# A change to a kernel

A Trainium2 kernel in raw Bass. Each change is traced through the code before it is run; then its result is given, and at the end why.

## The inputs

From the reference program:

~~~python
kernel_name = 'mk_lm_tower_d2_tok_ids256_r4_7c9a2e'
~~~

The reference program's inputs, by name, type and shape:

~~~text
x: int32 [64, 256]
L0_tok_emb_table: float32 [256, 64]
L0_tok_W1: float32 [64, 128]
L0_tok_b1: float32 [64]
L0_tok_W2: float32 [64, 64]
L0_tok_b2: float32 [64]
L0_tok_gamma: float32 [64]
L0_tok_beta: float32 [64]
L0_attn_x_mix: float32 [6, 64]
L0_attn_W_r: float32 [64, 64]
L0_attn_W_k: float32 [64, 64]
L0_attn_W_v: float32 [64, 64]
L0_attn_W_o: float32 [64, 64]
L0_attn_A_w: float32 [64, 64]
L0_attn_B_w: float32 [64, 64]
L0_attn_b_w: float32 [64]
L0_attn_A_a: float32 [64, 64]
L0_attn_B_a: float32 [64, 64]
L0_attn_b_a: float32 [64]
L0_attn_A_g: float32 [64, 128]
L0_attn_B_g: float32 [128, 64]
L0_attn_k_k: float32 [64]
L0_attn_k_a: float32 [64]
L0_attn_r_k: float32 [64]
L0_attn_gn_w: float32 [64]
L0_attn_gn_b: float32 [64]
L0_ffn_gamma: float32 [64]
L0_ffn_beta: float32 [64]
L0_ffn_Wr: float32 [64, 8]
L0_ffn_br: float32 [8]
L0_ffn_W1: float32 [8, 64, 128]
L0_ffn_b1: float32 [8, 128]
L0_ffn_W2: float32 [8, 128, 64]
L0_ffn_b2: float32 [8, 64]
L1_attn_qkv_w: float32 [64, 192]
L1_attn_qkv_b: float32 [192]
L1_attn_proj_w: float32 [64, 64]
L1_attn_proj_b: float32 [64]
L1_ffn_W_gat: float32 [64, 16]
L1_ffn_att_src: float32 [4, 4]
L1_ffn_att_dst: float32 [4, 4]
L1_ffn_b_gat: float32 [16]
L1_ffn_ln_gamma: float32 [16]
L1_ffn_ln_beta: float32 [16]
L1_ffn_W1: float32 [4, 64, 128]
L1_ffn_b1: float32 [4, 128]
L1_ffn_W2: float32 [4, 128, 64]
L1_ffn_b2: float32 [4, 64]
L1_ffn_edge_index: int32 [2, 262144]
~~~

## The kernel

This version passes the check below. Parts that the changes do not touch are left out, as marked.

~~~python
from contextlib import ExitStack
import numpy as np
import concourse.bass as bass
from concourse import mybir
ALU=mybir.AluOpType; ACT=mybir.ActivationFunctionType; AX=mybir.AxisListType
F32=mybir.dt.float32; I32=mybir.dt.int32; U32=mybir.dt.uint32; BF16=mybir.dt.bfloat16
P=128; D=64; M=16384; NT=M//P; EPS=1e-5
HALVES=[(0,slice(0,D)),(1,slice(D,P))]
GI=16
AI=32
T=256; C=64; NC=T//C; LANES=2; ITERS=64//2//LANES
DECAY=-0.6065306597126334
# ... lines 13 to 20 left out
RC=EC
CW=64; NCH=RC//CW; NB=3; FPC=2
OOB=float(1<<20)
BIG=1e30
# ... lines 25 to 30 stand in the diff
def merge_at(j,half):
    start=sum(14+i for i in range(1,j))
    return (start+1+(half*(1+j)))%2
def network():
    steps=[("x",1<<b,1<<lv if lv<LOC else 0) for lv in range(1,LOC+1) for b in range(lv-1,-1,-1)]
# ... lines 36 to 39 left out
def prog(nc, x, embT_d, w1T_d, tb1_d, w2T_d, rows_d, proj_d, wv_d, ag_d, lora_d, bg_d, wo_d, cols_d,
         gam_d, wr_d, br_d, w1_d, b1_d, w2_d, b2_d, qkv_d, proj1_d, wg_d, att_d, lw1_d, lb1_d, lw2_d, lb2_d, fin_d, edges, out):
    with ExitStack() as ctx:
        sb=lambda n,s,d=F32: ctx.enter_context(nc.sbuf_tensor(n,s,d))
        pt=lambda n,s,d=F32: ctx.enter_context(nc.psum_tensor(n,s,d))
        sem=lambda n: ctx.enter_context(nc.semaphore(n))
# ... lines 46 to 49 left out
        H=sb("h_res",[P,NT,D]); ident=sb("ident",[P,P]); ones_f=sb("ones_f",[P,P])
        A0=0; C0=12164; D0=31620; TOTAL=42300; S0=TOTAL-2*RC
        arena=sb("arena",[P,TOTAL])
        def bump(off,end):
            at=[off]
            def take(shape,dt=F32):
                n=int(np.prod(shape)); n=n if dt!=BF16 else (n+1)//2
                v=arena[:,at[0]:at[0]+n]; at[0]+=n
                assert at[0]<=end,(at[0],end)
                if dt!=F32: v=v.bitcast(dt)
                if len(shape)==2: v=v.rearrange("p (a b) -> p a b",b=shape[1])
                if len(shape)==3: v=v.rearrange("p (a b c) -> p a b c",b=shape[1],c=shape[2])
                return v
            take.at=at
            return take
        PS=[pt(f"bank{k}",[P,512]) for k in range(8)]
        zero_b=sb("zero_b",[P,P],BF16); rowp_f=sb("rowp_f",[P,1]); rowp_i=sb("rowp_i",[P,1],I32); rowbase=sb("rowbase",[P,1])
        sgn_i=sb("sign_bits",[P,8],I32); sgn=sb("signs",[P,8]); sgm=sb("sign_changes",[P,8])
        thr=sb("node_thresholds",[P,NT],I32); frow=sb("row_firsts_all",[P,P]); piv=sb("pivots",[P,RC//64]); prevk=sb("previous_row_last",[P,1])
        r1=sb("search_a",[P,NT]); r2=sb("search_b",[P,NT]); r3=sb("search_c",[P,NT]); idx1=sb("pivot_row_idx",[P,NT],I32); idx2=sb("key_block_idx",[P,NT],I32)
        endp=sb("end_pos",[P,NT]); startp=sb("start_pos",[P,NT]); none_=sb("no_edges",[P,NT]); sidx=sb("start_idx",[P,NT],I32); eidx=sb("end_idx",[P,NT],I32)
        zrow=sb("zero_word",[1,1]); rowk=sb("row_flags",[P,8]); rowi=sb("row_ints",[P,8],I32); fidx=sb("first_end_idx",[P,1],I32); didx=sb("first_dst_idx",[P,1],I32)
# ... lines 72 to 78 stand in the diff
        s_sd=sem("sort_block_ready"); s_st=sem("sort_block_stored"); s_sl=sem("sort_block_loaded")
        s_ks=sem("keys_stored"); s_fr=sem("row_firsts_loaded"); s_i2=sem("search_indices_ready"); s_l2=sem("pivots_gathered"); s_l3=sem("blocks_gathered")
        s_eps=sem("end_positions_ready"); s_ep=sem("end_positions_stored"); s_epl=sem("start_positions_loaded"); s_zf=sem("zeros_for_terms_ready"); s_zs=sem("terms_zeroed")
# ... lines 82 to 88 stand in the diff
        vraw=front([D]); vx=front([D]); vs=front([D])
        graw=front([2,P]); gx=front([2,P]); gsf=front([2,P])
# ... lines 91 to 99 left out
        s_tv=sem("table_variance")
        early=bump(front.at[0],S0); dst_i=early([EC],I32); src_i=early([EC],I32)
        L=[]
        for l in range(LANES):
            B=Lane(PS[4*l:4*l+4],sem(f"pe_step_{l}"),sem(f"act_step_{l}"),sem(f"dve_step_{l}"),1); L.append(B)
            B.ld=sem(f"tokens_loaded_{l}"); B.tk=front([512],I32)
# ... lines 106 to 115 left out
        s_w=sem("weights_loaded"); s_c=sem("masks_ready"); s_cb=sem("masks_copied"); s_prep=sem("weights_ready");
        s_t=sem("table_matmul"); s_ta=sem("table_act"); s_tt=sem("table_ready"); s_out=sem("out_stored"); s_z=sem("zeros_ready"); s_g=sem("pool_chain")
        col=lambda n: cols[:,COLS.index(n):COLS.index(n)+1]
        STEPS=dict(pe=PE_STEPS,act=ACT_STEPS,dve=DVE_STEPS)
        def mk(eng,me):
            def wait(l,i,*names):
                for e,st,sm in (("pe",PE_STEPS,L[l].pe),("act",ACT_STEPS,L[l].act),("dve",DVE_STEPS,L[l].dve)):
                    at=[st.index(nm.split(":")[1]) for nm in names if nm.split(":")[0]==e]
                    if at: eng.wait_ge(sm,i*len(st)+max(at)+(2 if e=="dve" else 1))
# ... lines 125 to 128 left out
        s_mc=sem("layer_masks_ready")
        con=bump(D0+4400,S0)
        fgam=con([2]); fwr=con([8]); fbr=con([8]); fw1=con([8,P]); fb1=con([8]); fw2=con([8,D]); fb2=con([D]); i2=con([D])
        con2=bump(D0+5130,S0)
# ... lines 133 to 139 stand in the diff
        s_la=sem("norm_to_act"); s_lb=sem("norm_from_act"); s_lc=sem("norm_log")
        def lanes(pref,n,banks,first=0):
            return [Lane(PS[l*banks:(l+1)*banks],sem(f"{pref}_pe_{l}"),sem(f"{pref}_act_{l}"),sem(f"{pref}_dve_{l}"),first) for l in range(n)]
        big=bump(A0,C0); xTa=big([NT//2,P]); sel=big([8,P])
        take=bump(C0+8192,D0)
        GC=NT//2; lgs=take([GC,8]); t8=take([GC,8]); q0=take([GC,8]); q1=take([GC,8]); lg2=take([GC,8])
        m1=take([GC]); m2=take([GC]); i1=take([GC]); dd0=take([GC]); w12=take([2,GC]); iom=take([8]); pm_i=take([1],I32); pm=take([1])
        wfa=take([NT+4,8]); gT=take([8,512])
        FL=[]
        for l in range(2):
            B=Lane(PS[4*l:4*l+4],None,None,None,0); FL.append(B)
            B.hT=big([2,512]); B.hS=take([2,512]); B.oT=take([512])
            B.h,B.g,B.y,B.bk=(sem(f"ffn0_{n}_{l}") for n in ("hidden","gates_spread","summed","turned_back"))
            B.ge,B.ev,B.mu,B.ha=(sem(f"ffn0_{n}_{l}") for n in ("gelu","sum_copied","gated","added"))
        s_xn=sem("ffn0_norm_half"); s_xt=sem("ffn0_turned"); s_xs=sem("ffn0_turned_copied"); s_lg=sem("ffn0_logits"); s_gd=sem("ffn0_gate_difference"); s_gt=sem("ffn0_gate_tanh")
        s_gw=sem("ffn0_gates"); s_wt=sem("ffn0_gates_turned"); s_ws=sem("ffn0_gates_copied"); s_fc=sem("ffn0_constants"); NK=NT//8
# ... lines 156 to 165 left out
        s_xst=[sem("xT_stored_0"),sem("xT_stored_1")]; s_tst=[sem("table_stored_0"),sem("table_stored_1")]
        s_xld=[sem("xT_loaded_0"),sem("xT_loaded_1")]; s_yst=[[sem(f"y{q}_stored_{l}") for l in range(2)] for q in range(2)]
        s_fw=sem("layer0_weights_loaded"); s_w2=sem("layer1_weights_loaded"); s_one=sem("ones_rows_ready")
# ... lines 169 to 172 left out
        def ended(eng,L,steps,iters):
            for B in L:
                for e,sm in (("pe",B.pe),("act",B.act),("dve",B.dve)):
# ... lines 176 to 189 stand in the diff
        s_fin=sem("final_rows_loaded"); s_ya=sem("y_added")
        block=ctx.enter_context(nc.Block())
        keys2=keys_d.rearrange("(p c) -> p c",p=P); keysb=keys_d.rearrange("(b k) -> b k",k=64)
        sort2=sort_d.rearrange("(p c) -> p c",p=P); sortx=sort_d.rearrange("(p q l) -> q p l",p=P,q=P)
        sums3=sums_d.rearrange("(p c) f -> p c f",p=P)
        x4=xTd.rearrange("(n p) t -> p n t",p=D); y4=yd.rearrange("(n p) (q f) -> p n q f",p=P,q=2)
        @block.sync
        def _(sp):
            sp.dma_start(dst_i, edges[1].rearrange("(p c) -> p c",p=P)).then_inc(s_ld,16)
            sp.dma_start(src_i, edges[0].rearrange("(p c) -> p c",p=P)).then_inc(s_ld,16)
            sp.dma_start(fin[:,:,:],fin_d).then_inc(s_fin,16)
# ... lines 201 to 215 left out
            with nc.allow_non_contiguous_dma(reason="one word per row"):
                sp.dma_start(first_d.unsqueeze(1),piv[:,0:1]).then_inc(s_ks,16)
            sp.dma_start(ep_d[0:1].unsqueeze(0),zrow[:,:]).then_inc(s_ep,16)
            sp.wait_ge(s_ks,48)
            sp.dma_start(frow[:,:],first_d.unsqueeze(0).broadcast_to((P,P))).then_inc(s_fr,16)
            with nc.allow_non_contiguous_dma(reason="one word per row"):
                sp.dma_start(prevk[1:P,:],keys2[0:P-1,RC-1:RC]).then_inc(s_fr,16)
# ... lines 223 to 225 left out
            for dst,src in [(fgam,gam_d),(fwr,wr_d),(fbr,br_d),(fw1,w1_d),(fb1,b1_d),(fw2,w2_d)]+[(fb2[32*k:32*k+8],b2_d) for k in range(4)]:
                sp.dma_start(dst,src).then_inc(s_fw,16)
            for B in FL: sp.wait_ge(B.ha,NK); sp.wait_ge(B.y,8*NK)
            for dst,src in [(aw[0:D+1],qkv_d),(ap[0:D+1],proj1_d),(gw[0:D],wg_d),(gatt,att_d),(lw1[0:D],lw1_d),(lb1,lb1_d),(lw2,lw2_d),(lb2,lb2_d)]:
                sp.dma_start(dst,src).then_inc(s_w2,16)
            sp.wait_ge(s_eps,1)
            with nc.allow_non_contiguous_dma(reason="node order"):
                sp.dma_start(ep_d[1:M+1].rearrange("(t q) -> q t",q=P),endp[:,:]).then_inc(s_ep,16)
# ... lines 234 to 236 left out
            t4=tbl.rearrange("(n p) f -> p n f",p=P)
            sp.wait_ge(s_zf,1)
            sp.dma_start(ad_e.rearrange("(p a b) f -> p a (b f)",p=P,a=16),zfill.unsqueeze(1).broadcast_to((P,16,512))).then_inc(s_zs,16)
            with sp.Fori(0,GI) as i:
                for l in range(2):
                    need(sp,GL[l],G_STEPS,i,"act:xTs")
                    sp.dma_start(x4[:,bass.ds(i*2+l,1),:],GL[l].xT[0:D].unsqueeze(1)).then_inc(s_xst[l],16)
                    need(sp,GL[l],G_STEPS,i,"dve:rd")
                    sp.dma_start(t4[:,bass.ds((i*2+l)*4,4),:],nodeG[:,bass.ds((i*2+l)*4,4),:]).then_inc(s_tst[l],16)
            ended(sp,GL,G_STEPS,GI)
            for l in range(2): sp.wait_ge(s_xst[l],16*GI); sp.wait_ge(s_tst[l],16*GI)
            def y_load(i):
                for l in range(2):
                    if i: need(sp,YL[l],Y_STEPS,i-1,"pe:h3")
                    sp.dma_start(YL[l].xT[0:D].unsqueeze(1),x4[:,i*2+l:i*2+l+1,:]).then_inc(s_xld[l],16)
# ... lines 252 to 257 left out
            sp.wait_ge(s_ads,16*NT)
# ... lines 259 to 268 left out
            def y_in(i,first):
                for b in range(2):
                    if not first: sp.wait_ge(s_yu,2*i+b-1)
                    sp.dma_start(yb[b],yv[:,bass.ds((i*2+b)*8,8),:]).then_inc(s_yl[b],16)
# ... lines 273 to 281 stand in the diff
            def lk(ins):
                n[0]+=1; ins.then_inc(s_g,1); pool.wait_ge(s_g,n[0])
            lk(G.iota(rowp_i[:,:], pattern=[[0,1]], base=0, channel_multiplier=1))
            lk(G.iota(sgn_i[:,:], pattern=[[0,8]], base=0, channel_multiplier=1))
            lk(G.iota(thr[:,:], pattern=[[P,NT]], base=1, channel_multiplier=1))
            lk(G.memset(zrow[:,:],0.0)); lk(G.memset(prevk[:,:],0.0))
            G.memset(zero_b[:,:],0.0).then_inc(s_const,1)
# ... lines 289 to 291 left out
            G.memset(ones_f[:,:],1.0).then_inc(s_mc,1)
            pool.wait_ge(s_mc,1)
            lk(G.memset(raw[:,:,:],0.0))
            lk(G.memset(graw[:,:,:],0.0)); lk(G.memset(wo[:,:,:],0.0)); G.memset(lora[:,:,:],0.0).then_inc(s_z,1)
# ... lines 296 to 306 left out
            lk(G.iota(jb_i[:,:],pattern=[[1,4],[0,16]],base=0,channel_multiplier=0))
            G.iota(pb_i[:,:],pattern=[[0,1]],base=0,channel_multiplier=1).then_inc(s_c,1)
            pool.wait_ge(s_c,1)
            for l in range(LANES): pool.wait_ge(L[l].ld,16*(ITERS+1))
            for l in range(LANES): pool.wait_ge(L[l].dve,ITERS*len(DVE_STEPS)+1); pool.wait_ge(L[l].pe,ITERS*len(PE_STEPS)); pool.wait_ge(L[l].act,ITERS*len(ACT_STEPS))
# ... lines 312 to 321 stand in the diff
                    need(pool,GL[l],G_STEPS,i,"dve:rd")
                    for t in range((i*2+l)*4,(i*2+l)*4+4):
                        G.indirect_dma_start(out=ad_e,out_offset=bass.IndirectOffsetOnAxis(ap=sidx[:,t:t+1],axis=0),
                            in_=nodeG[:,t,20:24],in_offset=None,bounds_check=NE-1,oob_is_err=False).then_inc(s_ads,16)
            ended(pool,GL,G_STEPS,GI)
            for l in range(2): pool.wait_ge(s_tst[l],16*GI)
            G.indirect_dma_start(out=dst0,out_offset=None,in_=tbl,in_offset=bass.IndirectOffsetOnAxis(ap=didx[:,0:1],axis=0)).then_inc(s_d0,16)
            for j in range(NCH):
                if j>=NB: pool.wait_ge(s_sst[j%NB],16*(j//NB))
                for c in range(CW):
                    G.indirect_dma_start(out=rch[:,j%NB,c,:],out_offset=None,in_=tbl,
                        in_offset=bass.IndirectOffsetOnAxis(ap=gidx[:,j*CW+c:j*CW+c+1],axis=0)).then_inc(s_gat[j%NB],16)
            for k in range(NB): pool.wait_ge(s_sst[k],16*len(range(k,NCH,NB)))
            G.indirect_dma_start(out=fixr,out_offset=None,in_=sums_d,in_offset=bass.IndirectOffsetOnAxis(ap=fidx[:,0:1],axis=0)).then_inc(s_fg,16)
            pool.wait_ge(s_fw2,1)
# ... lines 337 to 343 stand in the diff
            ps0=L[0].ps
            pe.wait_ge(s_w,16*16)
# ... lines 346 to 353 left out
            def it(i):
# ... lines 355 to 400 left out
                def each(o,a,b,l,B):
# ... lines 402 to 537 left out
            def turned(g):
                pe.wait_ge(s_xn,g//8+1)
# ... lines 540 to 565 left out
            def spread(l,n):
                B=FL[l]; k=n//8; s=32*((k%2)*2+l)
                if n: pe.wait_ge(B.mu,n)
                mm(B.ps[2][:,:],sel[s:s+8,n%8,:],gT[s:s+8,k//2,:]).then_inc(B.g,1)
            def summed(l,n):
                B=FL[l]; e=n%8; k=n//8; s=32*((k%2)*2+l); o=HALVES[e%2][1]
                pe.wait_ge(B.mu,n+1)
# ... lines 573 to 592 left out
            for B in FL: pe.wait_ge(B.ha,NK); pe.wait_ge(B.ge,LAST); pe.wait_ge(B.mu,LAST)
# ... lines 594 to 660 left out
        def _(act):
            A=nc.scalar
            act.wait_ge(s_t,1)
            A.activation(hT[:,:],L[0].ps[0][0:D,0:256],ACT.Relu,bias=tb1[:,0:1]).then_inc(s_ta,1)
            for k in range(2):
                act.wait_ge(s_tv,k+1)
                A.activation(tst[:,0:2],tst[:,2:4],ACT.Ln).then_inc(s_ta,1)
                act.wait_ge(s_ta,2+2*k)
                A.activation(tst[:,0:2],tst[:,0:2],ACT.Exp,scale=-0.5).then_inc(s_ta,1)
# ... lines 670 to 672 left out
            for l in range(LANES): act.dma_start(L[l].tk[:,:],xr[l:l+1,:].broadcast_to((P,512))).then_inc(L[l].ld,16)
            def it(i):
# ... lines 675 to 679 left out
                for l in range(LANES):
                    wait(l,i,"dve:oneh")
                    act.dma_start(L[l].tk[:,:],xr[bass.ds((i+1)*LANES+l,1),:].broadcast_to((P,512))).then_inc(L[l].ld,16)
# ... lines 683 to 711 left out
                step(lambda B:A.activation(B.st[:,:,2],B.st[:,:,1],ACT.Ln,scale=1.0/D,bias=lnb[:,1:2]),"dve:var")
                step(lambda B:A.activation(B.st[:,:,3],B.st[:,:,2],ACT.Exp,scale=-0.5),"act:lnv")
                step(lambda B:A.copy(B.yT[:,:],B.ps[2][:,T:2*T]),"pe:yT")
            with act.Fori(0,ITERS) as i:
# ... lines 716 to 732 stand in the diff
                A.activation(xTa[:,4*g:4*g+4,:].rearrange("p u t -> p (u t)"),PS[g%2][:,:],ACT.Identity,scale=fgam[:,0:1],bias=fgam[:,1:2]).then_inc(s_xs,1)
            for c in range(2):
                act.wait_ge(s_gd,c+1)
                A.activation(dd0,dd0,ACT.Tanh,scale=0.5).then_inc(s_gt,1)
# ... lines 737 to 739 left out
            for n in range(8*NK):
                for B in FL:
                    act.wait_ge(B.h,n+1)
                    if n>=2: act.wait_ge(B.mu,n-1)
                    A.activation(B.hT[:,n%2,:],B.ps[n%2][:,:],ACT.Gelu,bias=fb1[:,n%8:n%8+1]).then_inc(B.ge,1)
                if n%8==0 and n or n==8*NK-1:
                    k=n//8-1 if n<8*NK-1 else NK-1
                    for B in FL:
                        act.wait_ge(B.y,8*k+8)
# ... lines 749 to 755 stand in the diff
                    for l,B in enumerate(AL):
                        need(act,B,A_STEPS,i,*names)
                        fn(B,l).then_inc(B.act,1)
                def xs(B,l):
                    return A.copy(B.xs.unsqueeze(1),xn[:,bass.ds(i*4+l,1),:])
# ... lines 761 to 764 left out
                step(q,"pe:qkv")
                step(lambda B,l:A.activation(B.E,B.E,ACT.Exp,scale=8**-0.5),"dve:sb")
# ... lines 767 to 773 stand in the diff
                        need(act,B,G_STEPS,i,*names)
                        fn(B,l).then_inc(B.act,1)
                step(lambda B,l:A.copy(B.xs,xn[:,bass.ds((i*2+l)*4,4),:]))
# ... lines 777 to 787 left out
            for j in range(NCH):
                for i in range(FPC*j,min(FPC*j+FPC,GI)):
                    for u in range(4):
                        for B in YL:
                            need(act,B,Y_STEPS,i,f"pe:h{u}")
                            A.activation(B.hT[:,u%2,:],B.ps[u%2][:,:],ACT.Gelu,bias=lb1[:,u:u+1]).then_inc(B.act,1)
                act.wait_ge(s_xa,j+1)
                A.activation(xe,xe,ACT.Exp).then_inc(s_xd,1)
            for k in range(2):
# ... lines 797 to 812 stand in the diff
            def lk(ins):
                n[0]+=1; ins.then_inc(s_v,1); dve.wait_ge(s_v,n[0])
            dve.wait_ge(s_const,1)
            V.tensor_copy(rowp_f[:,:],rowp_i[:,:])
# ... lines 817 to 857 left out
            def norm(dst,k):
                lk(V.tensor_reduce(tst[:,2:4],h0,AX.X,ALU.add))
                lk(V.tensor_scalar(tst[:,2:4],tst[:,2:4],1.0/D,None,ALU.mult))
                lk(V.tensor_tensor(dst,h0,tst[:,2:4].unsqueeze(2).broadcast_to((P,2,D)),ALU.subtract))
                lk(V.tensor_tensor(tm[:,:,:],dst,dst,ALU.mult))
                lk(V.tensor_reduce(tst[:,2:4],tm[:,:,:],AX.X,ALU.add))
                V.tensor_scalar(tst[:,2:4],tst[:,2:4],1.0/D,EPS,ALU.mult,ALU.add).then_inc(s_tv,1)
                dve.wait_ge(s_ta,3+2*k)
                lk(V.tensor_tensor(dst,dst,tst[:,0:2].unsqueeze(2).broadcast_to((P,2,D)),ALU.mult))
# ... lines 867 to 878 left out
            def exchange(d,up):
# ... lines 880 to 884 left out
                else:
                    x,y=(t.rearrange("p (g u b w d) -> p g u b w d",u=2,b=up//(2*d),w=2,d=d) for t in (x,y))
                    for u in range(2):
                        V.tensor_tensor(y[:,:,u,:,0,:],x[:,:,u,:,0,:],x[:,:,u,:,1,:],ALU.max if u else ALU.min)
                        last=V.tensor_tensor(y[:,:,u,:,1,:],x[:,:,u,:,0,:],x[:,:,u,:,1,:],ALU.min if u else ALU.max)
                    lk(last)
            def below(t0,n,w,keys,c,out):
                lk(V.tensor_tensor(c,keys,thf[:,t0:t0+n].unsqueeze(2).broadcast_to((P,n,w)),ALU.is_lt))
                lk(V.tensor_reduce(out[:,t0:t0+n],c,AX.X,ALU.add))
            def sort_step():
                k=at[0]; at[0]+=1
                if k<len(NET):
# ... lines 897 to 902 left out
                    else:
                        assert src[0]==merge_at((d+1)//2,(d+1)%2)
                        V.tensor_copy(rowbase[:,:],rowp_f[:,:]).then_inc(s_sd,1)
                        src[0]=1-src[0]
                elif k==len(NET):
                    assert src[0]==0
                    lk(V.tensor_copy(piv[:,:],K[0].rearrange("p (j k) -> p j k",k=64)[:,:,0]))
                    V.tensor_copy(rowbase[:,:],rowp_f[:,:]).then_inc(s_sd,1)
# ... lines 911 to 914 left out
                elif k==len(NET)+PASS+1:
                    lk(V.tensor_scalar(r1[:,:],r1[:,:],-1.0,0.0,ALU.add,ALU.max))
                    V.tensor_copy(idx1[:,:],r1[:,:]).then_inc(s_i2,1)
# ... lines 918 to 927 left out
            def it(i):
# ... lines 929 to 979 left out
                step(lambda B,l:V.tensor_tensor(H[:,bass.ds((i*LANES+l)*4,4),:].rearrange("p (h t) d -> p h t d",t=2),B.ps[0][:,T:2*T].rearrange("p (t h d) -> p h t d",t=2,h=2),B.h0[:,:,:].rearrange("p (h t) d -> p h t d",t=2),ALU.add),"pe:wo","act:h0s")
            for i in range(ITERS): it(i)
            while at[0]<SORT: sort_step()
# ... lines 983 to 1006 stand in the diff
            lk(V.tensor_scalar(pm_i,rowp_i[:,:],31,None,ALU.bitwise_and))
            lk(V.tensor_copy(pm,pm_i))
            lk(V.tensor_scalar(t8[:,0,:],iot[:,:],pm[:,0:1],None,ALU.is_equal))
            V.tensor_copy(sel,t8[:,0,:].unsqueeze(2).broadcast_to((P,8,P))).then_inc(s_fc,1)
# ... lines 1011 to 1013 left out
            for c in range(2):
# ... lines 1015 to 1024 left out
                V.tensor_tensor(dd0,m1,m2,ALU.subtract).then_inc(s_gd,1)
                dve.wait_ge(s_gt,c+1)
                V.tensor_scalar(w12[:,0,:],dd0,0.5,0.5,ALU.mult,ALU.add)
                lk(V.tensor_scalar(w12[:,1,:],dd0,-0.5,0.5,ALU.mult,ALU.add))
                V.tensor_tensor(q0,q0,g8(w12[:,0,:]),ALU.mult)
# ... lines 1030 to 1036 stand in the diff
                        dve.wait_ge(B.bk,k+1)
                        v=H[:,8*k:8*k+8,:].rearrange("p (u a) d -> p u a d",a=2)[:,:,l,:]
                        V.tensor_tensor(v,v,B.ps[3][:,0:256].rearrange("p (u d) -> p u d",u=4),ALU.add).then_inc(B.ha,1)
                    if x<8*NK:
                        dve.wait_ge(B.ge,x+1); dve.wait_ge(B.g,x+1)
# ... lines 1042 to 1049 stand in the diff
            V.tensor_scalar(hmask,iot[:,:],mkf[:,1:2],None,ALU.is_equal)
            V.tensor_scalar(vmask,iot[:,0:2],mkf[:,0:1],None,ALU.is_equal)
# ... lines 1052 to 1055 left out
            dve.wait_ge(s_w2,16*8)
            h8=lambda t: t.unsqueeze(2).broadcast_to((P,8,D))
# ... lines 1058 to 1077 stand in the diff
                    V.tensor_scalar(rowi[:,0:1],prevk[:,:].bitcast(I32),14,None,ALU.logical_shift_right)
                    V.tensor_scalar(didx[:,:],kd[:,0:1],16383,None,ALU.bitwise_and)
# ... lines 1080 to 1087 left out
                if i==31:
# ... lines 1089 to 1101 left out
                    V.tensor_copy(sidx[:,:],r2[:,:]).then_inc(s_gi,1)
                    dve.wait_ge(s_gi,1)
            for i in range(AI):
# ... lines 1105 to 1116 left out
                step(lambda B,l:V.tensor_reduce(B.rs,B.E,AX.X,ALU.add),"act:ex")
                step(lambda B,l:V.reciprocal(B.rs,B.rs),"dve:sm")
                step(lambda B,l:V.tensor_tensor(B.o.rearrange("p (h d) -> p h d",h=8),B.ps[0][:,384:448].rearrange("p (h d) -> p h d",h=8),B.rs.unsqueeze(2).broadcast_to((P,8,8)),ALU.mult),"pe:pv","dve:rc")
                def hh(B,l):
                    v=H[:,bass.ds(i*4+l,1),:]
# ... lines 1122 to 1128 stand in the diff
                    for l,B in enumerate(GL):
                        need(dve,B,G_STEPS,i,*names)
# ... lines 1131 to 1149 left out
            for j in range(NCH):
# ... lines 1151 to 1155 left out
                for f in range(4):
                    last=V.tensor_tensor_scan(adx[:,cs,f],cont[:,cs],adx[:,cs,f],0.0 if j==0 else adx[:,c0-1,f:f+1],ALU.mult,ALU.add)
# ... lines 1158 to 1162 left out
                for f in range(4):
                    last=V.tensor_tensor_scan(mm_[:,1:CW+1,f],neg[:,cs],ee[:,:,f],carry[:,1-b,20+f:21+f],ALU.add,ALU.max)
# ... lines 1165 to 1167 left out
                V.tensor_tensor(xe[:,0],xe[:,0],mm_[:,1:CW+1,:],ALU.subtract).then_inc(s_xa,1)
# ... lines 1169 to 1173 left out
                for f in range(20):
                    last=V.tensor_tensor_scan(R[:,:,f],xe[:,0,:,head(f)],R[:,:,f],carry[:,1-b,f:f+1],ALU.mult,ALU.add)
# ... lines 1176 to 1182 left out
            V.tensor_copy(rowx[:,2,:],rowk[:,6:7].broadcast_to((P,20))).then_inc(s_ct,1)
# ... lines 1184 to 1190 left out
            V.tensor_tensor(cT[0:20,3,:],cT[0:20,3,:],cM[0:20,1:P+1],ALU.subtract).then_inc(s_ca,1)
# ... lines 1192 to 1194 left out
            dve.wait_ge(s_cp,2); dve.wait_ge(s_fg,16)
# ... lines 1196 to 1200 left out
            V.tensor_tensor(fixw[:,1,:],crow[:,1,16:20],fixw[:,1,:],ALU.subtract).then_inc(s_ca,1)
            dve.wait_ge(s_ce,2)
            f4=lambda t: t.rearrange("p (g e) -> p g e",e=4); w4=lambda k: fixw[:,k,:].unsqueeze(2).broadcast_to((P,4,4))
            for k,t in ((0,fixr),(1,crow[:,0,:])):
                V.tensor_tensor(f4(t[:,0:16]),f4(t[:,0:16]),w4(k),ALU.mult)
                last=V.tensor_tensor(t[:,16:20],t[:,16:20],fixw[:,k,:],ALU.mult)
# ... lines 1207 to 1220 stand in the diff
                V.tensor_tensor(F.nx[:,1],esf[:,ts,:],F.den,ALU.subtract).then_inc(s_na,1)
                dve.wait_ge(s_na,g+1)
                dve.wait_ge(s_ne,g+1)
                V.tensor_tensor(F.den,E[:,:,16:20],F.nx[:,0],ALU.mult)
# ... lines 1225 to 1232 left out
                lk(V.scalar_tensor_tensor(out=F.agg,in0=c16(0),scalar=-1.0/16,in1=F.agg,op0=ALU.mult,op1=ALU.add))
                lk(V.tensor_tensor(F.asq,F.agg,F.agg,ALU.mult))
                V.tensor_reduce(F.st[:,1,:],F.asq,AX.X,ALU.add).then_inc(s_fv,1)
                dve.wait_ge(s_fr2,g+1)
# ... lines 1237 to 1269 stand in the diff
    import concourse.bacc as _bacc
    from concourse import mybir as _mybir
# ... lines 1272 to 1279 left out
    ins=dict(x=_np.concatenate([a['x'],_np.zeros((4,256),a['x'].dtype)]),embT=tok['emb_table'].T,w1T=tok['W1'][:,:64].T,tb1=c(tok['b1']),w2T=tok['W2'].T,
# ... lines 1281 to 1287 left out
        fin=rep(_np.stack([m['b_gat'],m['ln_gamma'],m['ln_beta']])),edges=m['edge_index'])
# ... lines 1289 to 1298 left out
~~~

## The check

Each version is built for the chip and then run in the instruction-level simulator with its race detector on. The run must end, and the outputs must be finite and agree with the reference within bounds. A version can fail by a data race, a semaphore race, a deadlock, NaN or inf, wrong values, a read of memory that it has not written, or a refusal by the build. The simulator fills memory that was never written with NaN and refuses most reads of bytes that still belong to an earlier tile.

## Change 1, to the kernel above

~~~diff
--- before.py
+++ after.py
@@ -25,6 +25,7 @@
 ROW=24
 KBIAS=0x20000000
 LOC=11; XL=7
+PIV0=2; PIVD=50; BLK0=(58,90); BLKD=(84,116)
 class Lane:
     def __init__(self,banks,pe,act,dve,first):
         self.ps=banks; self.pe=pe; self.act=act; self.dve=dve; self.first=first
@@ -72,7 +73,7 @@
         sorting=bump(S0,TOTAL); K=[sorting([RC]),sorting([RC])]
         late=bump(A0,C0); gidx=late([RC],I32); cont=late([RC]); neg=late([RC]); nodeG=late([NT,ROW]); esf=late([NT,4])
         rowx=late([3,20]); crow=late([2,20]); fixr=late([ROW]); fixw=late([2,4]); dst0=late([ROW]); cT=late([5,P]); cM=late([P+1]); cS=late([P+1]); zfill=bump(11400,C0)([512])
-        land2=bump(D0,TOTAL)([NT,32]); land3=bump(A0,C0)([NT,64]); same=bump(3*RC,C0)([RC])
+        land2=bump(D0,TOTAL)([NT,32]); land3=land2.rearrange("p t w -> p (t w)").rearrange("p (t w) -> p t w",w=64); same=bump(3*RC,C0)([RC])
         strm=bump(C0,D0); adx=strm([RC,4]); rch=strm([NB*CW,ROW]).rearrange("p (s c) f -> p s c f",s=NB)
         ee=strm([CW,4]); mm_=strm([CW+1,4]); xe=strm([2*CW,4]).rearrange("p (k c) f -> p k c f",k=2); carry=strm([2,ROW])
         s_ld=sem("edges_loaded"); s_const=sem("constants_ready"); s_v=sem("dve_step"); s_key=sem("keys_ready")
@@ -82,7 +83,7 @@
         s_gi=sem("gather_indices_ready"); s_ads=sem("dst_terms_scattered"); s_adl=sem("dst_terms_loaded"); s_d0=sem("first_dst_gathered")
         s_gat=[sem(f"gathered_{k}") for k in range(NB)]; s_sum=sem("sums_ready"); s_sst=[sem(f"sums_stored_{k}") for k in range(NB)]
         s_xa=sem("exp_arguments_ready"); s_xd=sem("exp_done"); s_ct=sem("carry_ready"); s_cp=sem("carry_transposed"); s_ca=sem("carry_exp_arguments"); s_ce=sem("carry_exp_done")
-        s_fg=sem("first_ends_gathered"); s_fw2=sem("first_ends_ready"); s_fs=sem("first_ends_scattered"); s_eg=[sem(f"ends_gathered_{g}") for g in range(NT//32)]
+        s_fg=sem("first_ends_gathered"); s_fw2=sem("first_ends_ready"); s_fs=sem("first_ends_scattered"); s_eg=[sem(f"ends_gathered_{g}") for g in range(4)]
         s_na=sem("node_exp_arguments"); s_ne=sem("node_exp_done")
         front=bump(A0,S0)
         raw=front([4,P]); wx=front([4,P]); ws=front([4,P])
@@ -133,7 +134,7 @@
         aw=con2([3*D]); ap=con2([D]); hmask=con2([8]); vmask=con2([2])
         gw=con2([16]); gatt=con2([2,16]); lw1=con2([4,P]); lb1=con2([4]); lw2=con2([4,D]); lb2=con2([4,D])
         iot=sb("iota8",[P,8]); iot_i=sb("iota8_i",[P,8],I32); mk_i=sb("mask_iota",[P,2],I32); mkf=sb("mask_iota_f",[P,2])
-        eps=sb("eps",[P,1])
+        eps=sb("eps",[P,2])
         xn=bump(C0,D0)([NT,D])
         sq=bump(C0+8192,D0)([NT,D])
         lst=sb("ln_stat",[P,4,NT])
@@ -176,14 +177,14 @@
                     eng.wait_ge(sm,iters*len(steps[e])+(B.first if e=="dve" else 0))
         def four(t): return t.rearrange("p (a b) -> p a b",a=4)
         fin=sb("final_rows",[P,3,16])
-        GT=32; NG=NT//GT
-        fa_=bump(C0,C0+8192)
+        GT=40; GS=(24,40,40,24); G0=(0,24,64,104); NG=len(GS)
+        fa_=bump(C0,C0+8192+1024)
         FS=[]
         for k in range(2):
             F=Lane(None,None,None,None,0); FS.append(F)
-            F.agg=fa_([GT,16]); F.asq=fa_([GT,16]); F.sc8=fa_([GT,8]); F.m8=fa_([GT,8]); F.mi8=fa_([GT,8],U32); F.mf2=fa_([GT,2]); F.dd=fa_([GT]); F.w12=fa_([GT,2])
+            F.agg=fa_([GT,16]); F.asq=fa_([GT,16]); F.sc=fa_([GT,4]); F.sc2=fa_([GT,4]); F.t4=fa_([GT,4]); F.m1=fa_([GT]); F.m2=fa_([GT]); F.i1=fa_([GT]); F.dd=fa_([GT]); F.w12=fa_([GT,2])
             F.q4=fa_([2*GT,4]).rearrange("p (k n) e -> p k n e",k=2); F.wf4=fa_([GT,4]); F.st=fa_([4,GT]); F.nx=fa_([2*GT,4]).rearrange("p (k n) e -> p k n e",k=2); F.den=fa_([GT,4])
-        yt=fa_([8,4*D])
+        yt=fa_([8,4*D]); iom4=fa_([4])
         ends=bump(C0+8192+NB*CW*ROW+2048,D0)([NT,ROW])
         fy=bump(S0,TOTAL); yb=[fy([8,4*D]),fy([8,4*D])]
         s_th=sem("gate_difference_ready"); s_tw=sem("gate_tanh_ready"); s_yl=[sem("y_loaded_0"),sem("y_loaded_1")]; s_yu=sem("y_used"); s_fn=sem("tokens_ready"); s_fv=sem("final_variance"); s_fl=sem("final_log"); s_fr2=sem("final_rstd")
@@ -273,9 +274,7 @@
             y_in(0,True)
             with sp.Fori(1,NT//16) as i:
                 y_in(i,False)
-            sp.wait_ge(s_fn,1)
-            sp.dma_start(out.rearrange("(n p) f -> p n f",p=P), H[:,:,:]).then_inc(s_out,16)
-            sp.wait_ge(s_out,16)
+            sp.wait_ge(s_out,16*NG)
         @block.gpsimd
         def _(pool):
             G=nc.gpsimd; n=[0]
@@ -312,10 +311,13 @@
             G.memset(zfill,0.0).then_inc(s_zf,1)
             pool.wait_ge(s_i2,1)
             for t in range(NT):
+                if t%3==0: pool.wait_ge(FL[1].mu,PIV0+t//3)
                 G.indirect_dma_start(out=land2[:,t,:],out_offset=None,in_=piv_d,in_offset=bass.IndirectOffsetOnAxis(ap=idx1[:,t:t+1],axis=0)).then_inc(s_l2,16)
-            pool.wait_ge(s_i2,2)
-            for t in range(NT):
-                G.indirect_dma_start(out=land3[:,t,:],out_offset=None,in_=keysb,in_offset=bass.IndirectOffsetOnAxis(ap=idx2[:,t:t+1],axis=0)).then_inc(s_l3,16)
+            for c in range(2):
+                pool.wait_ge(s_i2,2+c)
+                for t in range(NT//2):
+                    if t%3==0: pool.wait_ge(FL[1].mu,BLK0[c]+t//3)
+                    G.indirect_dma_start(out=land3[:,t,:],out_offset=None,in_=keysb,in_offset=bass.IndirectOffsetOnAxis(ap=idx2[:,c*(NT//2)+t:c*(NT//2)+t+1],axis=0)).then_inc(s_l3,16)
             pool.wait_ge(s_gi,1); pool.wait_ge(s_zs,16)
             for i in range(GI):
                 for l in range(2):
@@ -337,7 +339,7 @@
             G.indirect_dma_start(out=sums_d,out_offset=bass.IndirectOffsetOnAxis(ap=fidx[:,0:1],axis=0),in_=fixr,in_offset=None).then_inc(s_fs,16)
             pool.wait_ge(s_fs,16)
             for t in range(NT):
-                G.indirect_dma_start(out=ends[:,t,:],out_offset=None,in_=sums_d,in_offset=bass.IndirectOffsetOnAxis(ap=eidx[:,t:t+1],axis=0)).then_inc(s_eg[t//GT],16)
+                G.indirect_dma_start(out=ends[:,t,:],out_offset=None,in_=sums_d,in_offset=bass.IndirectOffsetOnAxis(ap=eidx[:,t:t+1],axis=0)).then_inc(s_eg[sum(t>=a for a in G0)-1],16)
         @block.tensor
         def _(pe):
             mm=lambda o,a,b,st=True,sp_=True: nc.tensor.matmul(o,a,b,start=st,stop=sp_,skip_group_check=True)
@@ -716,17 +718,18 @@
                 it(i)
             for l in range(LANES): act.wait_ge(L[l].dve,ITERS*len(DVE_STEPS)+1)
             for l in range(LANES): act.wait_ge(L[l].ld,16*(ITERS+1))
-            nl=[0]
-            def norm_act(k):
+            def norm_act(k,twice=False):
                 for c in range(2):
                     h=slice(c*D,(c+1)*D)
-                    nl[0]+=1; act.wait_ge(s_la,nl[0])
+                    act.wait_ge(s_la,4*k+1+c)
                     A.activation(sq[:,h,:],xn[:,h,:],ACT.Square).then_inc(s_lb,1)
-                    nl[0]+=1; act.wait_ge(s_la,nl[0])
-                    A.activation(lst[:,2,h],lst[:,1,h],ACT.Ln,scale=1.0/D,bias=eps[:,0:1]).then_inc(s_lc,1)
-                    act.wait_ge(s_lc,nl[0]//2)
+                for c in range(2):
+                    h=slice(c*D,(c+1)*D)
+                    act.wait_ge(s_la,4*k+3+c)
+                    A.activation(lst[:,2,h],lst[:,1,h],ACT.Ln,scale=((1.0+EPS) if twice else 1.0)/D,bias=eps[:,1:2] if twice else eps[:,0:1]).then_inc(s_lc,1)
+                    act.wait_ge(s_lc,2*k+1+c)
                     A.activation(lst[:,3,h],lst[:,2,h],ACT.Exp,scale=-0.5).then_inc(s_lb,1)
-            norm_act(0); norm_act(1)
+            norm_act(0,twice=True)
             act.wait_ge(s_fw,16*10)
             for g in range(NK):
                 act.wait_ge(s_xt,g+1)
@@ -749,7 +752,7 @@
                         if k: act.wait_ge(B.bk,k)
                         A.copy(B.oT,B.ps[3][:,:]).then_inc(B.ev,1)
             for B in FL: act.wait_ge(B.ha,NK)
-            norm_act(2)
+            norm_act(1)
             s_=slice
             with act.Fori(0,AI) as i:
                 def step(fn,*names):
@@ -767,7 +770,7 @@
                 step(lambda B,l:A.copy(B.PT.rearrange("p a b -> p (a b)"),B.ps[1][:,:]),"pe:PT")
                 step(lambda B,l:A.copy(B.oT[0:D],B.ps[0][0:D,0:P]),"pe:oT")
             ended(act,AL,A_STEPS,AI)
-            norm_act(3)
+            norm_act(2)
             def gat(i,first):
                 def step(fn,*names):
                     for l,B in enumerate(GL):
@@ -797,16 +800,21 @@
                 act.wait_ge(s_ca,k+1)
                 v=(cT[0:20,3:5,:] if k==0 else fixw)
                 A.activation(v,v,ACT.Exp).then_inc(s_ce,1)
+            def store(g):
+                act.wait_ge(s_fn,g+1)
+                act.dma_start(out.rearrange("(n p) f -> p n f",p=P)[:,G0[g]:G0[g]+GS[g],:],H[:,G0[g]:G0[g]+GS[g],:]).then_inc(s_out,16)
             for g in range(NG):
-                F=FS[g%2]
+                F=FS[g%2]; n=GS[g]
                 act.wait_ge(s_na,g+1)
-                A.activation(F.nx,F.nx,ACT.Exp).then_inc(s_ne,1)
+                A.activation(F.nx[:,:,0:n,:],F.nx[:,:,0:n,:],ACT.Exp).then_inc(s_ne,1)
                 act.wait_ge(s_fv,g+1)
-                A.activation(F.st[:,2,:],F.st[:,1,:],ACT.Ln,scale=1.0/16,bias=eps[:,0:1]).then_inc(s_fl,1)
+                A.activation(F.st[:,2,0:n],F.st[:,1,0:n],ACT.Ln,scale=1.0/16,bias=eps[:,0:1]).then_inc(s_fl,1)
                 act.wait_ge(s_fl,g+1)
-                A.activation(F.st[:,3,:],F.st[:,2,:],ACT.Exp,scale=-0.5).then_inc(s_fr2,1)
+                A.activation(F.st[:,3,0:n],F.st[:,2,0:n],ACT.Exp,scale=-0.5).then_inc(s_fr2,1)
                 act.wait_ge(s_th,g+1)
-                A.activation(F.dd,F.dd,ACT.Tanh,scale=0.5).then_inc(s_tw,1)
+                A.activation(F.dd[:,0:n],F.dd[:,0:n],ACT.Tanh,scale=0.5).then_inc(s_tw,1)
+                if g: store(g-1)
+            store(NG-1)
         @block.vector
         def _(dve):
             V=nc.vector; n=[0]
@@ -983,24 +991,26 @@
             for l in range(LANES):
                 dve.wait_ge(L[l].ld,16*(ITERS+1))
                 dve.wait_ge(L[l].pe,ITERS*len(PE_STEPS)); dve.wait_ge(L[l].act,ITERS*len(ACT_STEPS)); dve.wait_ge(L[l].dve,ITERS*len(DVE_STEPS)+1)
-            lk(V.memset(eps[:,:],EPS))
+            V.memset(eps[:,1:2],EPS*EPS)
+            lk(V.memset(eps[:,0:1],EPS))
             dve.wait_ge(s_mc,1)
             lk(V.tensor_copy(iot[:,:],iot_i[:,:]))
-            nl=[0]; nb=[0]
-            def norm(src,dst,each=None):
-                for c in range(2):
-                    h=slice(c*D,(c+1)*D); row=lambda k: lst[:,k,h].unsqueeze(2).broadcast_to((P,D,D))
-                    lk(V.tensor_reduce(lst[:,0,h],src[:,h,:],AX.X,ALU.add))
-                    V.scalar_tensor_tensor(out=dst[:,h,:],in0=row(0),scalar=-1.0/D,in1=src[:,h,:],op0=ALU.mult,op1=ALU.add).then_inc(s_la,1)
-                    nl[0]+=1; nb[0]+=1; dve.wait_ge(s_la,nl[0]); dve.wait_ge(s_lb,nb[0])
+            def norm(k,each=None):
+                hs=[slice(c*D,(c+1)*D) for c in range(2)]; row=lambda r,h: lst[:,r,h].unsqueeze(2).broadcast_to((P,D,D))
+                for h in hs:
+                    lk(V.tensor_reduce(lst[:,0,h],H[:,h,:],AX.X,ALU.add))
+                    V.scalar_tensor_tensor(out=xn[:,h,:],in0=row(0,h),scalar=-1.0/D,in1=H[:,h,:],op0=ALU.mult,op1=ALU.add).then_inc(s_la,1)
+                for c,h in enumerate(hs):
+                    dve.wait_ge(s_lb,4*k+1+c)
                     V.tensor_reduce(lst[:,1,h],sq[:,h,:],AX.X,ALU.add).then_inc(s_la,1)
-                    nl[0]+=1; nb[0]+=1; dve.wait_ge(s_lb,nb[0])
-                    last=V.tensor_tensor(dst[:,h,:],dst[:,h,:],row(3),ALU.mult)
-                    if each is None: lk(last)
-                    else: last.then_inc(each,1); dve.wait_ge(each,c+1)
-            norm(H[:,:,:],xn)
+                for c,h in enumerate(hs):
+                    dve.wait_ge(s_lb,4*k+3+c); dve.wait_ge(s_la,4*k+1+c)
+                    last=V.tensor_tensor(xn[:,h,:],xn[:,h,:],row(3,h),ALU.mult)
+                    if each is not None: last.then_inc(each,1)
+                if each is None: lk(last)
+                else: dve.wait_ge(each,2)
             b4=lambda t: t.unsqueeze(1).broadcast_to((P,4)+tuple(t.shape[1:]))
-            norm(xn,xn,s_xn)
+            norm(0,s_xn)
             V.tensor_scalar(iom,iot[:,:],-8.0,None,ALU.add)
             V.memset(wfa[:,NT:NT+4,:],0.0)
             V.tensor_copy(i2[0:D],ident[0:D,0:D]); V.tensor_copy(i2[D:P],ident[D:P,D:P])
@@ -1030,7 +1040,29 @@
                 lk(V.tensor_tensor(q1,q1,g8(w12[:,1,:]),ALU.mult))
                 V.tensor_tensor(wfa[:,c*GC:(c+1)*GC,:],q0,q1,ALU.add).then_inc(s_gw,1)
                 dve.wait_ge(s_gw,c+1)
+            def search(x):
+                if PIVD<=x<PIVD+4:
+                    t0=(x-PIVD)*32
+                    if t0==0: dve.wait_ge(s_l2,16*NT)
+                    below(t0,32,32,land2[:,t0:t0+32,:],land2[:,t0:t0+32,:],r2)
+                if x==PIVD+4:
+                    lk(V.tensor_scalar(r1[:,:],r1[:,:],32.0,-1.0,ALU.mult,ALU.add))
+                    lk(V.tensor_tensor(r2[:,:],r2[:,:],r1[:,:],ALU.add))
+                    lk(V.tensor_scalar(r2[:,:],r2[:,:],0.0,None,ALU.max))
+                    V.tensor_copy(idx2[:,:],r2[:,:]).then_inc(s_i2,1)
+                for c in range(2):
+                    if BLKD[c]<=x<BLKD[c]+4:
+                        t0=(x-BLKD[c])*16
+                        if t0==0: dve.wait_ge(s_l3,16*(NT//2)*(c+1))
+                        below(c*(NT//2)+t0,16,64,land3[:,t0:t0+16,:],land3[:,t0:t0+16,:],r3)
+                if x==BLKD[0]+4: V.tensor_copy(rowbase[:,:],rowp_f[:,:]).then_inc(s_i2,1)
+                if x==BLKD[1]+4:
+                    lk(V.tensor_scalar(r2[:,:],r2[:,:],64.0,None,ALU.mult))
+                    lk(V.tensor_tensor(endp[:,:],r2[:,:],r3[:,:],ALU.add))
+                    lk(V.tensor_scalar(r1[:,:],endp[:,:],-1.0,0.0,ALU.add,ALU.max))
+                    V.tensor_copy(eidx[:,:],r1[:,:]).then_inc(s_eps,1)
             for x in range(8*NK+1):
+                search(x)
                 for l,B in enumerate(FL):
                     if x%8==1 and x>1 or x==8*NK:
                         k=x//8-1
@@ -1042,8 +1074,7 @@
                         if x>=2: dve.wait_ge(B.y,x-1)
                         V.tensor_tensor(B.hS[:,x%2,:],B.hT[:,x%2,:],B.ps[2][:,:],ALU.mult).then_inc(B.mu,1)
             for B in FL: dve.wait_ge(B.ha,NK); dve.wait_ge(B.y,8*NK); dve.wait_ge(B.bk,NK); dve.wait_ge(B.ge,8*NK); dve.wait_ge(B.ev,NK)
-            norm(H[:,:,:],xn)
-            V.memset(eps[:,:],EPS)
+            norm(1)
             lk(V.tensor_scalar(mk_i[:,1:2],mk_i[:,0:1],63,3,ALU.bitwise_and,ALU.logical_shift_right))
             lk(V.tensor_scalar(mk_i[:,0:1],mk_i[:,0:1],6,None,ALU.logical_shift_right))
             lk(V.tensor_copy(mkf[:,:],mk_i[:,:]))
@@ -1058,20 +1089,6 @@
             sc=lambda B: B.ps[1][:,:].rearrange("p (h j) -> p h j",h=8)
             def prepare(i):
                 ki=K[0].bitcast(I32); kd=K[1].bitcast(I32)
-                if i==13:
-                    dve.wait_ge(s_l2,16*NT)
-                    below(0,NT,32,land2,land2,r2)
-                    lk(V.tensor_scalar(r1[:,:],r1[:,:],32.0,-1.0,ALU.mult,ALU.add))
-                    lk(V.tensor_tensor(r2[:,:],r2[:,:],r1[:,:],ALU.add))
-                    lk(V.tensor_scalar(r2[:,:],r2[:,:],0.0,None,ALU.max))
-                    V.tensor_copy(idx2[:,:],r2[:,:]).then_inc(s_i2,1)
-                if i==24:
-                    dve.wait_ge(s_l3,16*NT)
-                    below(0,NT,64,land3,land3,r3)
-                    lk(V.tensor_scalar(r2[:,:],r2[:,:],64.0,None,ALU.mult))
-                    lk(V.tensor_tensor(endp[:,:],r2[:,:],r3[:,:],ALU.add))
-                    lk(V.tensor_scalar(r1[:,:],endp[:,:],-1.0,0.0,ALU.add,ALU.max))
-                    V.tensor_copy(eidx[:,:],r1[:,:]).then_inc(s_eps,1)
                 if i==25: lk(V.tensor_scalar(kd,ki,14,None,ALU.logical_shift_right))
                 if i==26:
                     V.tensor_scalar(gidx,ki,16383,None,ALU.bitwise_and)
@@ -1122,7 +1139,7 @@
                     return V.tensor_tensor(v,v,B.ps[0][:,448:512].unsqueeze(1),ALU.add)
                 step(hh,"pe:pj")
             ended(dve,AL,A_STEPS,AI)
-            norm(H[:,:,:],xn)
+            norm(2)
             for B in GL: V.memset(B.tm,0.0).then_inc(B.dve,1)
             with dve.Fori(0,GI) as i:
                 def step(fn,*names):
@@ -1207,14 +1224,16 @@
             lk(last)
             V.tensor_tensor(fixr[:,0:20],fixr[:,0:20],crow[:,0,:],ALU.add).then_inc(s_fw2,1)
             dve.wait_ge(s_fin,16)
+            lk(V.tensor_scalar(iom4,iot[:,0:4],-8.0,None,ALU.add))
             for g in range(NG):
-                F=FS[g%2]; ts=slice(g*GT,(g+1)*GT)
+                N=GS[g]; ts=slice(G0[g],G0[g]+N); F=Lane(None,None,None,None,0); W=FS[g%2]
+                F.agg,F.asq,F.sc,F.sc2,F.t4,F.m1,F.m2,F.i1,F.dd,F.w12,F.wf4,F.den=(t[:,0:N] for t in (W.agg,W.asq,W.sc,W.sc2,W.t4,W.m1,W.m2,W.i1,W.dd,W.w12,W.wf4,W.den))
+                F.q4,F.st,F.nx=W.q4[:,:,0:N,:],W.st[:,:,0:N],W.nx[:,:,0:N,:]
                 E=ends[:,ts,:]; G4=nodeG[:,ts,:]
-                g4=lambda t: t.rearrange("p n (g e) -> p n g e",g=4); x4_=lambda t: t.unsqueeze(3).broadcast_to((P,GT,4,4))
-                r16=lambda k: fin[:,k,:].unsqueeze(1).broadcast_to((P,GT,16)); c16=lambda k: F.st[:,k,:].unsqueeze(2).broadcast_to((P,GT,16))
-                e4=lambda t: t.unsqueeze(2).broadcast_to((P,GT,4))
-                V.memset(F.sc8[:,:,4:8],-BIG)
-                dve.wait_ge(s_eg[g],16*GT)
+                g4=lambda t: t.rearrange("p n (g e) -> p n g e",g=4); x4_=lambda t: t.unsqueeze(3).broadcast_to((P,N,4,4))
+                r16=lambda k: fin[:,k,:].unsqueeze(1).broadcast_to((P,N,16)); c16=lambda k: F.st[:,k,:].unsqueeze(2).broadcast_to((P,N,16))
+                e4=lambda t: t.unsqueeze(2).broadcast_to((P,N,4)); i4=iom4.unsqueeze(1).broadcast_to((P,N,4))
+                dve.wait_ge(s_eg[g],16*N)
                 lk(V.tensor_tensor(E[:,:,20:24],E[:,:,20:24],e4(none_[:,ts]),ALU.add))
                 lk(V.tensor_tensor(F.den,E[:,:,20:24],esf[:,ts,:],ALU.max))
                 V.tensor_tensor(F.nx[:,0],E[:,:,20:24],F.den,ALU.subtract)
@@ -1237,33 +1256,34 @@
                 lk(V.tensor_tensor(F.agg,F.agg,c16(3),ALU.mult))
                 lk(V.tensor_tensor(F.agg,F.agg,r16(1),ALU.mult))
                 lk(V.tensor_tensor(F.agg,F.agg,r16(2),ALU.add))
-                lk(V.tensor_reduce(F.sc8[:,:,0:4],F.agg.rearrange("p n (g e) -> p n e g",g=4),AX.X,ALU.add))
-                lk(V.tensor_scalar(F.sc8[:,:,0:4],F.sc8[:,:,0:4],0.25,None,ALU.mult))
-                for t in range(GT): last=V.max(F.m8[:,t,:],F.sc8[:,t,:])
-                lk(last)
-                for t in range(GT): last=V.max_index(F.mi8[:,t,:],F.m8[:,t,:],F.sc8[:,t,:])
-                lk(last)
-                lk(V.tensor_copy(F.mf2,F.mi8[:,:,0:2]))
-                V.tensor_tensor(F.dd,F.m8[:,:,0],F.m8[:,:,1],ALU.subtract).then_inc(s_th,1)
+                lk(V.tensor_reduce(F.sc,F.agg.rearrange("p n (g e) -> p n e g",g=4),AX.X,ALU.add))
+                lk(V.tensor_scalar(F.sc,F.sc,0.25,None,ALU.mult))
+                for k,(lv,m) in enumerate(((F.sc,F.m1),(F.sc2,F.m2))):
+                    lk(V.tensor_reduce(m,lv,AX.X,ALU.max))
+                    lk(V.tensor_tensor(F.t4,lv,e4(m),ALU.is_equal))
+                    lk(V.tensor_tensor(F.t4,F.t4,i4,ALU.mult))
+                    lk(V.tensor_reduce(F.i1,F.t4,AX.X,ALU.min))
+                    lk(V.tensor_tensor(F.q4[:,k],i4,e4(F.i1),ALU.is_equal))
+                    if k==0: lk(V.scalar_tensor_tensor(out=F.sc2,in0=F.q4[:,0],scalar=-BIG,in1=F.sc,op0=ALU.mult,op1=ALU.add))
+                V.tensor_tensor(F.dd,F.m1,F.m2,ALU.subtract).then_inc(s_th,1)
                 dve.wait_ge(s_tw,g+1)
                 V.tensor_scalar(F.w12[:,:,0],F.dd,0.5,0.5,ALU.mult,ALU.add)
                 lk(V.tensor_scalar(F.w12[:,:,1],F.dd,-0.5,0.5,ALU.mult,ALU.add))
-                for k in range(2): last=V.tensor_tensor(F.q4[:,k],iot[:,0:4].unsqueeze(1).broadcast_to((P,GT,4)),e4(F.mf2[:,:,k]),ALU.is_equal)
-                lk(last)
                 for k in range(2): last=V.tensor_tensor(F.q4[:,k],F.q4[:,k],e4(F.w12[:,:,k]),ALU.mult)
                 lk(last)
                 lk(V.tensor_tensor(F.wf4,F.q4[:,0],F.q4[:,1],ALU.add))
                 ey=lambda t: t.rearrange("p n (e d) -> p n e d",e=4)
-                for u in range(GT//8):
-                    k=g*(GT//8)+u; b=k%2
+                for u in range(N//8):
+                    k=G0[g]//8+u; b=k%2
                     dve.wait_ge(s_yl[b],16*(k//2)+16)
                     V.tensor_tensor(ey(yt),ey(yb[b]),F.wf4[:,u*8:u*8+8,:].unsqueeze(3).broadcast_to((P,8,4,D)),ALU.mult).then_inc(s_yu,1)
                     dve.wait_ge(s_yu,k+1)
                     lk(V.tensor_tensor(yt[:,:,0:2*D],yt[:,:,0:2*D],yt[:,:,2*D:4*D],ALU.add))
                     lk(V.tensor_tensor(yt[:,:,0:D],yt[:,:,0:D],yt[:,:,D:2*D],ALU.add))
                     v=H[:,k*8:k*8+8,:]
-                    lk(V.tensor_tensor(v,v,yt[:,:,0:D],ALU.add))
-            V.tensor_copy(rowbase[:,:],rowp_f[:,:]).then_inc(s_fn,1)
+                    last=V.tensor_tensor(v,v,yt[:,:,0:D],ALU.add)
+                    if u<N//8-1: lk(last)
+                    else: last.then_inc(s_fn,1); dve.wait_ge(s_fn,g+1)
 _NAMES="x embT w1T tb1 w2T rows proj wv ag lora bg wo cols gam wr br w1 b1 w2 b2 qkv proj1 wg att lw1 lb1 lw2 lb2 fin edges".split()
 def kernel(**q):
     import numpy as _np
~~~

### Trace

1. Hunks in order.
- New constants `PIV0`, `PIVD`, `BLK0`, `BLKD`.
- `land3` becomes a 64-word view of `land2`.
- `s_eg` keeps four semaphores, by literal.
- `eps` gains a column.
- `GT`, `GS`, `G0`, `NG` and the `FS` buffers change; `fa_` gets 1024 more words; `iom4` is new.
- sync drops the output store and waits for `16*NG`.
- gpsimd paces its gathers on `FL[1].mu`, with block gathers in two halves.
- scalar: `norm_act(k,twice)` with constant counts, three calls, and per-group `store`.
- vector: `norm(k,each)`, `search(x)` inside the ffn loop, two blocks removed from `prepare`, and a new top-2 in the final part.

2. Does the landing area collide with ffn0? `land2` starts at D0=31620 and holds 128*32=4096 words, ending at 35716. `con` starts at D0+4400=36020. The ffn `take` starts at 12164+8192=20356. Its sizes are 5*512 + 4*64 + 128 + 8+1+1 + 1056 + 4096 + 2*(1024+512) = 11178, ending at 31534, below D0. `big` ends at 8192+1024+2048=11264, below C0. `xn` and `sq` end at 28548. Nothing printed touches 31620..35716 during ffn0. The pool reaches its gathers only after waiting for the lanes' `dve`, `pe` and `act`.

3. Pacing of pivots. The pool waits `mu>=2+t//3`; for t=127 that is 44. At x=50 vector waits `s_l2>=2048`, having issued 50 increments of `FL[1].mu` (x=0..49). 44<=50, so no cycle. At x=50..53, `below(t0,32,32,...)` takes t0=0,32,64,96, covering 128.

4. Pacing of blocks. At x=54 `idx2` gives `s_i2` its second count, after every `below` passed through `lk`. Half 0 waits `s_i2>=2` and mu up to 58+21=79; vector waits for 1024 at x=84, with mu 84. Slices t0=0,16,32,48 read `land3` and use thresholds 0..63. At x=88 the `rowbase` copy gives `s_i2` 3. Half 1 needs mu up to 90+21=111, waited at x=116. Thresholds and `r3` are offset by 64. At x=120 `endp` and `eidx` are written; `range(8*NK+1)` goes to 128, so the branch is reached.

5. Can half 1 overwrite half 0, or its completions fill half 0's wait? Its first gather is issued after `s_i2>=3`. Vector signals that only after waiting `s_l3>=1024` and finishing the reads through `lk`. All half 0 increments are therefore in before half 1 issues. The move from `land2` to `land3` is ordered the same way by `s_l2` and `s_i2>=2`.

6. Removed `prepare` blocks at i==13 and i==24: the waits went with them and reappear in `search`. `r1` keeps its value from the sort steps, and no printed ffn line writes `r1`, `r2` or `r3`. sync waits `s_eps` after its `ha` and `y` waits; an earlier increment only satisfies it sooner. `same` at 3*RC no longer shares bytes with a landing area.

7. Norm semaphores. For k=0, `s_la` counts are 1,2 (subtract) and 3,4 (reduce). ACT squares on 1 and 2, and runs Ln on 3 and 4. `s_lb` is 1,2 for the squares and 3,4 for Exp. Vector reduces on `s_lb` 1,2 and multiplies on 3,4. `s_lc` waits are 1,2. For k=2, `s_la` is 9..12, `s_lb` 9..12 and `s_lc` 5,6. Three calls stand on each side. The in-place multiply of `xn` waits `s_lb>=4k+3`, which follows both squares, and `s_la>=4k+1+c` covers its own subtract. The read of Exp's row is covered by the same `s_lb`.

8. Is the fused double norm the same value? With variance v, the first gives y=x/sqrt(v+e), whose variance is v/(v+e). The second gives x/sqrt(v+e(v+e)) = x/sqrt(v(1+e)+e²). ACT uses scale `(1.0+EPS)/D` and bias `eps[:,1:2]`=EPS*EPS. The mean of y is zero. Equal, and `H` is untouched. `eps` column 1 is written before the `lk` on column 0, ahead of any `s_la`. The removed later memset rewrote a value already there. `s_xn` still gets two counts.

9. Final buffers, words per copy at GT=40: 640+640+160+160+160+40*4+80+320+160+160+320+160 = 3160. Checking the terms again: 1280+480=1760, +160=1920, +80=2000, +320=2320, +160+160=2640, +320=2960, +160=3120. The first total was wrong; 3120 stands. Two copies are 6240, `yt` ends at 8288 and `iom4` at 8292, under 9216.

10. That passes 8192, so `yt` and `iom4` cover the first 100 words of `rch`, slot 0. Is a store of that slot still reading? The pool waits `s_sst[k]` for all three slots before issuing the `s_fg` gather. Vector has `dve.wait_ge(s_fg,16)` before the final part. The chain orders the stores before `iom4` and `yt`. `ends` starts at C0+14848, clear of both.

11. Groups. 24+40+40+24=128. The pool's index gives 0 for t<24, 1 for 24..63, 2 for 64..103, 3 after; counts are 384, 640, 640, 384, matching `16*N`. Chunks k are 0..2, 3..7, 8..12, 13..15, so `s_yl` and `s_yu` advance as before through 16. Twelve names receive twelve slices. ACT reads `nx`, `st` and `dd` over the same n elements that vector wrote, so no stale tail is read. Both sides wait per g before a copy is reused at g+2.

12. Top-2. `iom4` is -8..-5, so equal lanes times `i4` are negative and the rest 0; `min` gives the lowest matching index. The one-hot goes to `q4[:,k]`. `sc2` subtracts 1e30 at the winner only and leaves the others exact. `m1-m2` is the gate difference. Each producer ahead of `m1-m2` in the top-2 passes through `lk`. Operands are fp32 in SBUF with at most three free dims. `q4` is complete before it is weighted.

13. Store. ACT waits `s_fn>=g+1`; vector increments it on the last `H` add of the group, earlier adds having passed `lk`. In iteration g=1 ACT calls `store(0)` after the tanh of group 1, and vector finished group 0 before starting group 1, so nothing is circular. sync waits 64 from four DMAs; the Trainium skill's DMA page ("DMA: Bandwidth & Descriptors") makes only the full count meaningful, and this is the full sum.

14. Weighing. The first norm, search timing, group counts and space all close. The riskiest new access is `yt`/`iom4` over `rch` slot 0, closed by the `s_fg` wait behind the pool's `s_sst` waits. Next is the reuse of `land2` bytes, closed by `s_i2`. Left-out users of D0..D0+4096 during ffn0 and local names in unseen lines remain a small doubt. The forecast is that the version passes.

Verdict before the run: it passes the check (chance of passing: 88 in 100).

### Result

The version failed with a data race.

~~~text
RaceCondition: Single-core race (core 0)
READ(arena) without proper synchronization with prior op WRITE(arena) which is DVE instruction #2261, but this READ is only synchronized with DVE instructions through #2260.
Prior Instruction I-18477 : DVE TensorTensor wait:S[norm_to_act]>=5 out=[dt.float32@arena_set+12164:[[42300, 128], [1, 4096]]] in=[dt.float32@arena_set+12164:[[42300, 128], [1, 4096]], dt.float32@ln_stat_set+384:[[512, 128], [1, 64], [0, 64]]] op=AluOpType.mult 
Current Instruction I-12907 : ACT TensorCopy out=[dt.float32@arena_set+20356:[[42300, 128], [1, 64]]] in=[dt.float32@arena_set:R[Activation_tmp_12916][[42300, 128], [1, 64]]]  update:S[attn1_act_0]++1
~~~

## Trying a fix

The message says that ACT reads `arena` while the write by DVE #2261 is not covered; ACT is ordered only behind #2260. The write, I-18477, is the 64-tile multiply at 12164, the first half of `xn` at C0, waiting `norm_to_act>=5`: `norm(1)` with c=0. The read, I-12907, is `attn1_act_0`'s copy into 20356, from `xs`. The rewritten `norm` puts both multiplies after all `s_la` increments. ACT's last such wait, 8, covers the second reduce, #2260. Before the change, half 0 was multiplied before half 1 signalled `s_la`, which covered the loop's first reads. `lk(last)` signals `s_v`, which only vector is shown awaiting. `norm(2)` and the graph lanes' unnamed `xs` copy have the same gap. Both multiplies must signal ACT; in `norm(0)` both already raise `s_xn`, there for the tensor engine, so all three calls can share it.

~~~diff
--- before.py
+++ after.py
@@ -730,4 +730,5 @@
                     act.wait_ge(s_lc,2*k+1+c)
                     A.activation(lst[:,3,h],lst[:,2,h],ACT.Exp,scale=-0.5).then_inc(s_lb,1)
+                if k: act.wait_ge(s_xn,2*k+2)
             norm_act(0,twice=True)
             act.wait_ge(s_fw,16*10)
@@ -996,5 +997,5 @@
             dve.wait_ge(s_mc,1)
             lk(V.tensor_copy(iot[:,:],iot_i[:,:]))
-            def norm(k,each=None):
+            def norm(k):
                 hs=[slice(c*D,(c+1)*D) for c in range(2)]; row=lambda r,h: lst[:,r,h].unsqueeze(2).broadcast_to((P,D,D))
                 for h in hs:
@@ -1007,9 +1008,8 @@
                     dve.wait_ge(s_lb,4*k+3+c); dve.wait_ge(s_la,4*k+1+c)
                     last=V.tensor_tensor(xn[:,h,:],xn[:,h,:],row(3,h),ALU.mult)
-                    if each is not None: last.then_inc(each,1)
-                if each is None: lk(last)
-                else: dve.wait_ge(each,2)
+                    last.then_inc(s_xn,1)
+                dve.wait_ge(s_xn,2*k+2)
             b4=lambda t: t.unsqueeze(1).broadcast_to((P,4)+tuple(t.shape[1:]))
-            norm(0,s_xn)
+            norm(0)
             V.tensor_scalar(iom,iot[:,:],-8.0,None,ALU.add)
             V.memset(wfa[:,NT:NT+4,:],0.0)
~~~

The three norms raise `s_xn` to 2, 4 and 6, and ACT waits 4 and 6 before its two loops, so both halves are complete before either copy. The multiplies need only ACT's earlier Exp results, so no cycle arises. The tensor engine's waits for 1 and 2 are satisfied before later increments, and no semaphore is added. The main risk is a left-out use of `s_xn` or a second race, in the final groups or search, that this one hid. Chance of passing: 85 in 100.

The patched version passed the check.

The run shows that one wait at the end of each later `norm_act`, with the multiplies' increments behind it, clears the race. No message reported the gap at `norm(2)`: it is read from the code, with the body of `need` left out. The run did not test that wait alone, and the patched version was not run on a chip. This is a cure. It gives up the overlap of ACT's first copies with half 1's multiply. "Both multiplies must signal ACT" is too strong: `lk(last)` elsewhere lets a later vector instruction cover earlier ones, so for ACT the second increment alone would serve, with its waits counted to match. The tensor engine's waits for 1 and 2 still need both increments in `norm(0)`.

## Why change 1 failed

A value written by one engine is ready for another only once that engine awaits a signal given on the write's completion or ordered after it, directly or through a chain of waits. The architecture page of the Trainium skill supplies the rule: engines are ordered only by semaphores. A signal from the reduce ahead of the multiply cannot serve.

Before the change, half 0's multiply passed `lk` ahead of half 1's `s_la` increments. Half 1 is first read at i=16, after ACT has awaited `"dve:sb"` of earlier trips. On a chip the copy may read unscaled values; whether timing would hide this was not tested.

The trace in hindsight. Step 7 fell short, though its counts hold. It counted `s_la`, `s_lb` and `s_lc` inside the norm and closed there, never asking who reads `xn` after the last multiply. It assumed that matching counts meant the result was handed over.

The question could be asked from printed lines: `norm_act(1)` ends with Exp, an input of the multiply, and `xs` then reads `xn`. Of the three calls, only `norm(0,s_xn)` signalled its multiplies on a semaphore that another engine is shown to await. Comparing the old loop half by half would have exposed the lost order.

Step 14's claim that the first norm closes is right, but it never weighed the other two calls. So it was wrong to name `yt`/`iom4` as the riskiest new access, and its forecast of a pass was false. The patched version leaves those final buffers as they were and passes. In step 9 the listed terms already add to 3120; 3160 was a slip of addition, and the corrected figure stands. The recounted sums of steps 2, 3, 4 and 10 hold.

To carry over. When a two-half loop is split into separate passes, find the first reader of each half's final write on another engine and name the semaphore it awaits; the old interleaving may have ordered half 0 through half 1's handshake.
